# A change to a kernel

A Trainium2 kernel in Tile. Each change is traced through the code before it is run; then its result is given, and at the end why.

## The inputs

From the reference program:

~~~python
kernel_name = 'mk_xattn_seq_d1_seqx_r2_3ba68d'
~~~

The reference program's inputs, by name, type and shape:

~~~text
x: float32 [2, 2048, 512]
ctx_1024: float32 [2, 154, 512]
mask_BxS2_ik0: int32 [2, 154]
L0_xattn_ln0_w: float32 [512]
L0_xattn_ln0_b: float32 [512]
L0_xattn_qkv_w: float32 [1536, 512]
L0_xattn_sa_proj_w: float32 [512, 512]
L0_xattn_ln1_w: float32 [512]
L0_xattn_ln1_b: float32 [512]
L0_xattn_q_w: float32 [512, 512]
L0_xattn_k_w: float32 [512, 512]
L0_xattn_v_w: float32 [512, 512]
L0_xattn_ca_proj_w: float32 [512, 512]
L0_xattn_ln2_w: float32 [512]
L0_xattn_ln2_b: float32 [512]
L0_xattn_fc1_w: float32 [2048, 512]
L0_xattn_fc1_b: float32 [2048]
L0_xattn_fc2_w: float32 [512, 2048]
L0_xattn_fc2_b: float32 [512]
~~~

## The kernel

This version passes the check below. Parts that the changes do not touch are left out, as marked.

~~~python
import itertools
from contextlib import ExitStack
import concourse.bass as bass
import concourse.tile as tile
from concourse import mybir
from concourse._compat import with_exitstack
from concourse.masks import make_identity
F32 = mybir.dt.float32
F32R = mybir.dt.float32r
BF16 = mybir.dt.bfloat16
F16 = mybir.dt.float16
I32 = mybir.dt.int32
AF = mybir.ActivationFunctionType
ALU = mybir.AluOpType
AX = mybir.AxisListType
PSUM = bass.MemoryType.PSUM
P = 128
B, N, DIM = 2, 2048, 512
# ... lines 19 to 24 stand in the diff
BLK = 512
NBLK = N // BLK
TT = BLK // P
BLOCKS = [(b, n) for b in range(B) for n in range(NBLK)]
SCALE = HD ** -0.5
EPS = 1e-5
C1, C2 = 3.0, 11.0 / 128.0
GMAX = 40.0
KROWS = 3 * HD + 1
class Block:
    def __init__(self, ctx, tc, ins, out):
        self.ctx, self.tc, self.nc = ctx, tc, tc.nc
        self.i, self.out = ins, out
        nc = self.nc
        cp = ctx.enter_context(tc.tile_pool(name="const", bufs=1, reuse_waits="tile"))
        self.cp = cp
        self.ident = cp.tile([P, P], F32, name="ident")
        make_identity(nc, self.ident)
        self.nhalf = cp.tile([P, TT], F32, name="nhalf")
# ... lines 44 to 49 left out
    def split_chunk(self, stage, name, w, src, kc, c, n, tag="wst", bufs=None, eng=None,
                    hi_act=False):
        nc = self.nc
        st = stage.tile([P, n], F32, name=f"{name}_st_{kc}_{c}", tag=tag, bufs=bufs)
# ... lines 54 to 65 left out
    def norm(self, wk, xt, tag):
        nc = self.nc
        st = wk.tile([P, TT, 6], F32, f"st{tag}", "lnst")
# ... lines 69 to 80 left out
    def norm_T(self, wk, mm, z, which, tag):
# ... lines 82 to 84 left out
        for kc in range(KC):
# ... lines 86 to 96 left out
            nc.scalar.activation(zf, pt, AF.Identity,
                                 scale=self.lnp[:, 2 * which, kc:kc + 1],
                                 bias=self.lnp[:, 2 * which + 1, kc:kc + 1])
# ... lines 100 to 102 left out
    def split(self, pool, src, shape, tag):
        nc = self.nc
        hi = pool.tile(shape, F32R, name=f"h{tag}", tag="sph")
        lo = pool.tile(shape, F32R, name=f"l{tag}", tag="spl")
        nc.vector.tensor_copy(hi, src)
        nc.gpsimd.tensor_sub(lo, src, hi.bitcast(F32))
        return hi, lo
    def prod(self, pt, stat, mov, kcs=KC, start=True, stop=True):
        nc = self.nc
        k = 0
        for kc in range(kcs):
            for a, b in ((0, 0), (0, 1), (1, 0)):
                nc.tensor.matmul(pt, stat(kc)[a], mov(kc)[b], start=start and k == 0,
                                 stop=stop and k == 3 * kcs - 1)
                k += 1
class Work:
    TAGS = {"xt": 2, "z": 1, "zh": 2, "zl": 2, "g": 4, "gh": 3, "gl": 3}
    def __init__(self, pool, **bufs):
        self.pool, self.bufs = pool, {**self.TAGS, **bufs}
    def tile(self, shape, dtype, name, tag):
        return self.pool.tile(shape, dtype, name=name, tag=tag, bufs=self.bufs.get(tag, 2))
class Later:
    def __init__(self, lag):
        self.lag, self.queue = lag, []
    def add(self, f):
        self.queue.append(f)
        while len(self.queue) > self.lag:
            self.queue.pop(0)()
    def flush(self):
        while self.queue:
            self.queue.pop(0)()
class Fast:
    def __init__(self, ctx, blk):
        self.blk = blk
        tc, nc = blk.tc, blk.nc
        cp = ctx.enter_context(tc.tile_pool(name="fconst", bufs=1, side="right"))
# ... lines 139 to 146 stand in the diff
            for s, c in ((0, C1), (1, C2)):
                nc.gpsimd.memset(self.csq[HD * i:HD * (i + 1), s, i:i + 1], c)
        self.sel = cp.tile([P, 47], F32, name="sel")
        nc.vector.memset(self.sel, 0.0)
        nc.vector.memset(self.sel[:, 15:16], 1.0)
        nc.vector.memset(self.sel[:, 31:32], 1.0)
        self.QS = tc.dram_tile([B, 2, DIM, N], F16, name="QS")
        self.KS = tc.dram_tile([B, 2, DIM, N], F16, name="KS")
        self.G = tc.dram_tile([B, HEADS, N], F16, name="G")
        self.RD = tc.dram_tile([B, HEADS, N], F32, name="RD")
        self.SA = tc.dram_tile([B, HEADS, NBLK, HD, BLK], F32, name="SA")
    def split16(self, pool, pt, scale, n, tag, htag="gh"):
# ... lines 159 to 162 left out
        nc.vector.scalar_tensor_tensor(hl[:, 1, :], pt, scale, hl[:, 0, :], ALU.mult, ALU.subtract)
        nc.gpsimd.tensor_mul(sq, hl[:, 0, :], hl[:, 0, :])
        return hl, sq
    def norms(self, pt, s, sqs):
        for f in range(KC):
            self.blk.nc.tensor.matmul(pt[HD * f:HD * (f + 1), :], self.csq[:, s, :], sqs[f], start=True, stop=True,
                                      tile_position=(0, HD * f))
    def put_norms(self, dst, src):
        for f in range(KC):
            self.blk.nc.sync.dma_start(dst[4 * f:4 * f + 4], src[HD * f:HD * f + 4])
    def project(self, V):
        blk, tc, nc, ins = self.blk, self.blk.tc, self.blk.nc, self.blk.i
        with ExitStack() as es:
            wp = es.enter_context(tc.tile_pool(name="f1w", bufs=1, reuse_waits="tile"))
            sp = es.enter_context(tc.tile_pool(name="f1s", bufs=2, reuse_waits="tile"))
            wk = Work(sp, xt=1, g=3)
            ps = es.enter_context(tc.tile_pool(name="f1p", bufs=6, space=PSUM, reuse_waits="tile"))
            pn = es.enter_context(tc.tile_pool(name="f1n", bufs=1, space=PSUM, reuse_waits="tile"))
            mm = lambda name: ps.tile([P, BLK], F32, name=name, tag="mm")
            blocks = [(b, n) for b in range(B) for n in range(NBLK)]
            zs, xs = {}, {}
            def load(i):
                b, n = blocks[i]
                xs[i] = wk.tile([P, TT, DIM], F32, f"xfa{i}", "xt")
                for tt in range(TT):
                    r = n * BLK + tt * P
                    nc.sync.dma_start(xs[i][:, tt, :], ins["x"][b, r:r + P, :])
            def prep(i):
                zs[i] = blk.norm_T(wk, None if i else mm, blk.norm(wk, xs[i], f"fa{i}"), 0, f"fa{i}")
# ... lines 192 to 200 left out
            for i, (b, n) in enumerate(blocks):
# ... lines 202 to 204 left out
                if n == 0:
                    gq = sp.tile([P, N], F32, name=f"gq{b}", tag="gq", bufs=1)
                    km = sp.tile([P, NBLK + 1], F32, name=f"km{b}", tag="km")
# ... lines 208 to 212 left out
                for s, D in ((0, self.QS), (1, self.KS)):
                    nms.append(pn.tile([P, BLK], F32, name=f"n{t}_{s}", tag=f"n{s}"))
# ... lines 215 to 217 left out
                        pt = ps.tile([P, BLK], F32, name=f"pq{t}_{s}{f}", tag="mm")
# ... lines 219 to 228 left out
                    pt = ps.tile([P, BLK], F32, name=f"pv{t}_{tt}", tag="mm")
# ... lines 230 to 239 left out
                g16 = sp.tile([P, N], F16, name=f"g16{b}", tag="g16", bufs=1)
# ... lines 241 to 247 left out
        self.st[i] = K, Q
# ... lines 249 to 258 left out
    def attend(self, V, at):
        blk, tc, nc = self.blk, self.blk.tc, self.blk.nc
        with ExitStack() as es:
            qp = es.enter_context(tc.tile_pool(name="f2q", bufs=1, reuse_waits="tile"))
            sp = es.enter_context(tc.tile_pool(name="f2s", bufs=2, reuse_waits="tile"))
            pss = es.enter_context(tc.tile_pool(name="f2ps", bufs=2, space=PSUM, reuse_waits="tile"))
            psa = es.enter_context(tc.tile_pool(name="f2pa", bufs=1, space=PSUM, reuse_waits="tile"))
            NK, NQ, GRP, RING = N // P, N // 512, 3, 6
            ring = qp.tile([P, RING * NQ, 512], F32, name="ring")
            self.alloc_operands(qp, 1)
            st, sums = {"rest": []}, []
            LAST = B * HEADS - 1
            def bank(name, i):
                return psa.tile([P, 512], F32, name=name, tag=f"bank{i % 2}")
            def weigh(i, k):
                b, h = divmod(i, HEADS)
                r = slice(h * HD, (h + 1) * HD)
                c = (i * NK + k) % RING * NQ
                pk = ring[:, c:c + NQ, :]
                if k == 0:
                    st["av"] = bank(f"av{i}", i)
                    st["d"] = sp.tile([P, NQ, 512], F32, name=f"acc{i}", tag="acc")
                    st["p"] = sp.tile([P, NQ, 512], F32, name=f"accp{i}", tag="accp", bufs=1)
                    st["pd"] = st["pp"] = None
                av = st["av"]
                for q in range(NQ):
                    nc.tensor.matmul(av[32 * q:32 * q + 32, :], V[b][:, k, r], pk[:, q, :],
                                     start=k == 0, stop=k == NK - 1, tile_position=(0, 32 * q))
                w = "p" if k in (1, 3, 5, 8, 10, 12) else "d"
                e = nc.gpsimd if w == "p" else nc.vector
                if i == LAST and k >= NK - 2:
                    st["rest"].append(pk)
                elif st["p" + w] is None:
                    st["p" + w] = pk
                else:
                    e.tensor_add(st[w], st["p" + w], pk)
                    st["p" + w] = st[w]
                if k == NK - 1:
                    ao = sp.tile([P, 512], F32, name=f"ao{i}", tag="ao", bufs=1)
                    nc.vector.tensor_copy(ao, av)
                    nc.sync.dma_start(self.SA[b, h].rearrange("q d c -> (q d) c"), ao)
                    if i < LAST:
                        nc.vector.tensor_add(st["d"], st["d"], st["p"])
                        sums.append((i, [st["d"]]))
                    else:
                        sums.append((i, [st["d"], st["p"]] + st["rest"]))
            def total():
                i, accs = sums.pop(0)
                b, h = divmod(i, HEADS)
                den = bank(f"den{i}", i)
                for j, acc in enumerate(accs):
                    for q in range(NQ):
                        nc.tensor.matmul(den[32 * q:32 * q + 32, :], self.sel[:, 15 - h:47 - h], acc[:, q, :],
                                         start=j == 0, stop=j == len(accs) - 1, tile_position=(0, 32 * q))
                if h == 0:
                    st["den"] = sp.tile([P, 512], F32, name=f"dens{b}", tag="dens", bufs=1)
                    nc.vector.tensor_copy(st["den"], den)
                    return
                nc.vector.tensor_add(st["den"], st["den"], den)
                if h == HEADS - 1:
                    rd = st["den"]
                    nc.vector.reciprocal(rd, rd)
                    for q in range(NQ):
                        (nc.scalar if b else nc.sync).dma_start(self.RD[b, :, q * 512:(q + 1) * 512],
                                                                rd[32 * q:32 * q + HEADS, :])
# ... lines 324 to 333 left out
            for c in range(B * HEADS * NK * NQ):
# ... lines 335 to 343 left out
                if not group:
                    st["s"] = pss.tile([P, GRP, 512], F32, name=f"s{c}", tag="s")
# ... lines 346 to 354 left out
    def load_sa(self, pool, i):
        nc = self.blk.nc
        b, n = divmod(i, NBLK)
        tok = slice(n * BLK, (n + 1) * BLK)
        sa = pool.tile([P, KC, BLK], F32, name=f"sa3_{i}", tag="sa")
        rd = self.f3r.tile([P, KC, BLK], F32, name=f"rd3_{i}", tag="rd")
        for j in range(4):
            js = slice(j * HD, (j + 1) * HD)
            nc.sync.dma_start(sa[js], self.SA[b, j::4, n].rearrange("f d c -> d f c"))
            nc.sync.dma_start(rd[js], self.RD[b, j::4, tok].rearrange("(o f) t -> o f t", o=1)
                              .to_broadcast([HD, KC, BLK]))
        return sa, rd
    def split_sa(self, i, sa, rd):
        nc, sp = self.blk.nc, self.f3r
        ah = sp.tile([P, KC, BLK], F32R, name=f"ah3_{i}", tag="ah")
        al = sp.tile([P, KC, BLK], F32R, name=f"al3_{i}", tag="al")
        for f in range(KC):
            nc.vector.tensor_mul(sa[:, f, :], sa[:, f, :], rd[:, f, :])
            nc.vector.tensor_copy(ah[:, f, :], sa[:, f, :])
            (nc.vector if f % 2 else nc.gpsimd).tensor_sub(al[:, f, :], sa[:, f, :], ah[:, f, :].bitcast(F32))
        return ah, al
    def query(self, wk, banks, W, x1, A):
# ... lines 377 to 383 stand in the diff
                nc.sync.dma_start(X[i], rows(ins["x"], i))
            def proj(i):
                xt, (ah, al) = X[i], A.pop(i)
                for tt in range(TT):
                    pt = mm(f"pb3_{i}{tt}")
                    blk.prod(pt, lambda kc: (ah[:, kc, tt * P:(tt + 1) * P], al[:, kc, tt * P:(tt + 1) * P]),
                             lambda kc: [a[:, kc, :] for a in W["sa"]])
                    nc.vector.tensor_add(xt[:, tt, :], xt[:, tt, :], pt)
                T[i] = blk.norm(wk, xt, f"q3_{i}")
            def turn(i):
                T[i] = blk.norm_T(wk, mm, T[i], 1, f"q3_{i}")
            def queries(i, mm):
                b, n = BLOCKS[i]
                tok = slice(n * BLK, (n + 1) * BLK)
                zh, zl = T.pop(i)
                nm, sqs = banks.tile(f"n3_{i}", "den"), []
# ... lines 400 to 406 stand in the diff
                    pt = mm(f"pq3_{i}{f}")
                    for k in range(0, KC, 2):
                        blk.prod(pt, lambda kc: [w[:, k + kc, f * P:(f + 1) * P] for w in W["q"]],
                                 lambda kc: (zh[:, k + kc, :], zl[:, k + kc, :]), 2, k == 0, k == 2)
                        if k == 0:
                            yield
                    hl, sq = self.split16(sp, pt, SCALE, BLK, f"q3_{i}_{f}")
                    nc.sync.dma_start(self.QS[b, :, f * P:(f + 1) * P, tok].rearrange("s p t -> p s t"), hl)
                    sqs.append(sq)
                    later.add(close if f == KC - 1 else lambda: None)
                    yield
            later = Later(1)
            n = len(BLOCKS)
            load_x(0)
            A[1] = self.load_sa(sp, 1)
            for i in range(n + 2):
                if i + 1 < n:
                    load_x(i + 1)
                if i + 2 < n:
                    A[i + 2] = self.load_sa(sp, i + 2)
                if i < n:
                    proj(i)
                if i + 1 < n:
                    A[i + 1] = self.split_sa(i + 1, *A[i + 1])
                if i < n:
                    nc.sync.dma_start(rows(x1, i), X.pop(i))
                if i - 2 == n - 1:
                    self.load_q2(wk, 0)
# ... lines 435 to 448 stand in the diff
                if 0 <= i - 1 < n:
                    turn(i - 1)
            later.flush()
# ... lines 452 to 468 stand in the diff
                nc.vector.tensor_scalar_mul(dst, dst, -10000.0)
# ... lines 470 to 475 stand in the diff
            HW = DIM // 2
            sqs = []
            for wn, c in (("k", 0), ("k", 1), ("v", 0), ("v", 1)):
                w = blk.alloc_weight(sp, "fkv", KC, HW)
                for kc in range(KC):
                    blk.split_chunk(sp, f"f{wn}{c}", w, ins[f"{wn}_wT"][:, :, c * HW:(c + 1) * HW], kc, 0, HW,
                                    eng=nc.gpsimd)
                for _ in range(12):
# ... lines 484 to 496 stand in the diff
                    pt = bank[0](f"pk2{f}")[:, :B * S2]
                    blk.prod(pt, lambda kc: [a[:, kc, g * P:(g + 1) * P] for a in w],
                             lambda kc: (ch[:, kc, :], cl[:, kc, :]))
                    hl, sq = self.split16(sp, pt, 1.0, B * S2, f"k2{f}")
                    sqs.append(sq)
                    for i in range(4):
                        for s, o in ((0, 0), (1, 1), (0, 2)):
                            nc.sync.dma_start(K2[o * HD:(o + 1) * HD, 4 * f + i, :],
                                              hl[i * HD:(i + 1) * HD, s, :])
                    yield
            nm = bank[0]("nk2")[:, :B * S2]
# ... lines 508 to 522 stand in the diff
        tok = slice(n * BLK, (n + 1) * BLK)
        for half in range(2):
            hs = slice(half * HEADS // 2, (half + 1) * HEADS // 2)
            fs = slice(half * DIM // 2, (half + 1) * DIM // 2)
            q2 = wk.tile([KROWS, HEADS // 2, BLK], F16, f"q4_{i}{half}", ("zh", "z", "zh")[(2 * i + half) % 3])
            for s, at in ((0, 0), (0, 1), (1, 2)):
                nc.sync.dma_start(q2[at * HD:(at + 1) * HD],
# ... lines 530 to 562 stand in the diff
                r = wk.tile([P, BLK], F32, f"r4_{i}", "g")
                nc.vector.reciprocal(r, den)
                rd = rds.pop(i)
                for j in range(4):
                    nc.sync.dma_start(RD2[i, j], r[32 * j:32 * j + KC, :])
# ... lines 568 to 596 stand in the diff
                if half == 0:
                    pb[0] = banks.tile(f"pb4_{i}{tt}", "mm")
                blk.prod(pb[0], lambda kc: (ah[:, 2 * half + kc, tt * P:(tt + 1) * P],
                                            al[:, 2 * half + kc, tt * P:(tt + 1) * P]),
                         lambda kc: [a[:, 2 * half + kc, :] for a in wc], KC // 2, half == 0, half == 1)
                if half == 1:
                    nc.vector.tensor_add(xt[:, tt, :], xt[:, tt, :], pb[0])
                    if tt == TT - 1:
                        nc.sync.dma_start(rows(x2, i), xt)
            wc = blk.alloc_weight(wp, "fca", KC, DIM)
# ... lines 607 to 634 stand in the diff
                    if (i, f) in at:
                        at[i, f]()
            tail()
            for tt in range(TT):
                for half in range(2):
                    proj(n - 1, tt, half)
    def verdict(self):
        blk, tc, nc = self.blk, self.blk.tc, self.blk.nc
        for b in range(B):
            nc.vector.tensor_reduce(self.fl[:, B + b:B + b + 1], self.nq2[:, b, :], AX.X, ALU.max)
        nc.vector.tensor_add(self.fl[:, B:], self.fl[:, B:], self.km2)
        with tc.tile_pool(name="fv", bufs=1) as cp:
            m = cp.tile([P, 1], F32, name="vm")
            nc.vector.tensor_reduce(m, self.fl, AX.X, ALU.max)
            FD = tc.dram_tile([P, 1], F32, name="FD")
            nc.sync.dma_start(FD, m)
            r = cp.tile([1, P], F32, name="vr")
            nc.sync.dma_start(r, FD.rearrange("h o -> o h"))
            v = cp.tile([1, P], F32, name="vv")
# ... lines 654 to 658 left out
def general_attention(blk, x1, tag):
    tc, nc, ins = blk.tc, blk.nc, blk.i
# ... lines 661 to 663 left out
    with ExitStack() as es:
        vp = es.enter_context(tc.tile_pool(name=f"{tag}v", bufs=1, reuse_waits="tile"))
        V = [vp.tile([P, N // P, DIM], F32, name=f"{tag}V{b}") for b in range(B)]
        with ExitStack() as e1:
            wp = e1.enter_context(tc.tile_pool(name=f"{tag}w1", bufs=1, reuse_waits="tile"))
            sp = e1.enter_context(tc.tile_pool(name=f"{tag}s1", bufs=2, reuse_waits="tile"))
            ps = e1.enter_context(tc.tile_pool(name=f"{tag}p1", bufs=4, space=PSUM, reuse_waits="tile"))
            wh, wl = blk.split_weight(wp, sp, f"{tag}qkv", ins["qkv_wT"], KC, 3 * DIM, 512)
            for b in range(B):
                for n in range(NBLK):
                    t = f"{tag}a{b}_{n}"
                    xt = sp.tile([P, TT, DIM], F32, name=f"x{t}", tag="xt")
                    nc.sync.dma_start(xt, ins["x"][b, n * BLK:(n + 1) * BLK, :].rearrange("(t p) d -> p t d", p=P))
                    mm = lambda name: ps.tile([P, BLK], F32, name=name, tag="mm")
                    zh, zl = blk.norm_T(Work(sp), mm, blk.norm(Work(sp), xt, t), 0, t)
                    for f in range(8):
                        pt = ps.tile([P, BLK], F32, name=f"pq{t}_{f}", tag="mm")
# ... lines 681 to 687 left out
                        pt = ps.tile([P, BLK], F32, name=f"pv{t}_{tt}", tag="mm")
# ... lines 689 to 691 left out
        with ExitStack() as e2:
            qp = e2.enter_context(tc.tile_pool(name=f"{tag}q2", bufs=2, reuse_waits="tile"))
            pss = e2.enter_context(tc.tile_pool(name=f"{tag}ps", bufs=1, space=PSUM, reuse_waits="tile"))
            pst = e2.enter_context(tc.tile_pool(name=f"{tag}pt", bufs=2, space=PSUM, reuse_waits="tile"))
            for b in range(B):
                for h in range(HEADS):
# ... lines 698 to 702 left out
                    ot = qp.tile([P, N // P, HD], F32, name=f"o{t}", tag="o")
# ... lines 704 to 728 left out
    with ExitStack() as es:
        wp = es.enter_context(tc.tile_pool(name=f"{tag}w3", bufs=1, reuse_waits="tile"))
        sp = es.enter_context(tc.tile_pool(name=f"{tag}s3", bufs=1, reuse_waits="tile"))
        ps = es.enter_context(tc.tile_pool(name=f"{tag}p3", bufs=4, space=PSUM, reuse_waits="tile"))
        W = {}
        for n in ("sa", "q", "k", "v", "ca"):
            W[n] = blk.split_weight(wp, sp, f"{tag}{n}", ins[f"{n}_wT"], KC, DIM, 512)
        ch, cl = blk.split_weight(wp, sp, f"{tag}c", ins["ctxT"], KC, B * S2, B * S2)
        K2 = wp.tile([P, KC, B * S2], F32, name=f"{tag}K2")
        for f in range(KC):
            pt = ps.tile([P, B * S2], F32, name=f"{tag}pk{f}", tag="mm")
# ... lines 740 to 742 left out
        V2 = wp.tile([KT2, B, 2, DIM], F32, name=f"{tag}V2")
# ... lines 744 to 746 left out
                pt = ps.tile([KT2, DIM], F32, name=f"{tag}pv{b}{j}", tag="mm")
# ... lines 748 to 750 left out
        mi = wp.tile([P, B * S2], mybir.dt.int32, name=f"{tag}mi")
        nc.sync.dma_start(mi, ins["mask"].rearrange("(o b) s -> o (b s)", o=1).to_broadcast([P, B * S2]))
        bias = wp.tile([P, B, S2], F32, name=f"{tag}bias")
# ... lines 754 to 756 left out
        for b in range(B):
            for n in range(NBLK):
                t = f"{tag}c{b}_{n}"
                xt = sp.tile([P, TT, DIM], F32, name=f"x{t}", tag="xt")
# ... lines 761 to 764 left out
                def add_proj(src, w):
                    aT = sp.tile([P, KC, BLK], F32, name=f"aT{t}{w}", tag="aT")
                    for kc in range(KC):
                        pt = ps.tile([P, BLK], F32, name=f"pa{t}{w}{kc}", tag="mm")
# ... lines 769 to 771 left out
                    ah, al = blk.split(sp, aT, [P, KC, BLK], f"{t}{w}")
                    for tt in range(TT):
                        pt = ps.tile([P, DIM], F32, name=f"pb{t}{w}{tt}", tag="mm")
# ... lines 775 to 779 left out
                mm = lambda name: ps.tile([P, BLK], F32, name=name, tag="mm")
                zh, zl = blk.norm_T(wk, mm, blk.norm(wk, xt, t), 1, t)
                q2 = sp.tile([P, KC, BLK], F32, name=f"q2{t}", tag="q2")
                for f in range(KC):
                    pt = ps.tile([P, BLK], F32, name=f"pq{t}{f}", tag="mm")
# ... lines 785 to 787 left out
                ca = sp.tile([P, TT, DIM], F32, name=f"ca{t}", tag="sa")
                for tt in range(TT):
                    for h in range(HEADS):
                        u = f"{t}_{tt}_{h}"
                        r, f = HD * (h % 4), h // 4
                        s = ps.tile([P, S2], F32, name=f"s{u}", tag="mm")
                        nc.tensor.matmul(s, q2[r:r + HD, f, tt * P:(tt + 1) * P],
                                         K2[r:r + HD, f, b * S2:(b + 1) * S2], start=True, stop=True)
                        sb = sp.tile([P, S2], F32, name=f"sb{u}", tag="sb", bufs=2)
                        nc.vector.tensor_add(sb, s, bias[:, b, :])
                        m = sp.tile([P, 4], F32, name=f"m{u}", tag="m", bufs=2)
                        nc.vector.tensor_reduce(m[:, 0:1], sb, AX.X, ALU.max)
                        nc.vector.tensor_scalar_mul(m[:, 1:2], m[:, 0:1], -1.0)
                        p = sp.tile([P, S2], F32, name=f"p{u}", tag="p", bufs=2)
                        nc.scalar.activation(p, sb, AF.Exp, bias=m[:, 1:2], accum_out=m[:, 2:3])
                        nc.vector.reciprocal(m[:, 3:4], m[:, 2:3])
                        pt = ps.tile([KT2, 2, P], F32, name=f"pp{u}", tag="mm")
                        for j in range(2):
                            nc.tensor.transpose(pt[:, j, :], p[:, j * KT2:(j + 1) * KT2], blk.ident)
                        pT = sp.tile([KT2, 2, P], F32, name=f"pT{u}", tag="pT", bufs=2)
                        nc.scalar.copy(pT, pt)
                        o = ps.tile([P, HD], F32, name=f"o{u}", tag="o", bufs=2)
                        for j in range(2):
                            nc.tensor.matmul(o, pT[:, j, :], V2[:, b, j, h * HD:(h + 1) * HD],
                                             start=j == 0, stop=j == 1)
                        nc.vector.tensor_scalar_mul(ca[:, tt, h * HD:(h + 1) * HD], o, m[:, 3:4])
# ... lines 814 to 824 stand in the diff
def rows(a, i):
    b, n = BLOCKS[i]
    return a[b, n * BLK:(n + 1) * BLK, :].rearrange("(t p) d -> p t d", p=P)
class Mlp:
    def __init__(self, blk, wk, early, mm, banks, x, tag):
        self.blk, self.wk, self.mm, self.banks, self.x, self.tag = blk, wk, mm, banks, x, tag
        nc, ins = blk.nc, blk.i
        self.early, self.late = early, None
        self.W, self.T = {}, {}
    def weight(self, pool, j, c):
        blk, t = self.blk, f"{self.tag}w{j}{c}"
        src = blk.i["fc1_wT"][:, :, c * DIM:(c + 1) * DIM] if j == 1 else blk.i["fc2_wT"][:, 4 * c:4 * c + 4, :]
        self.W[j, c] = w = blk.alloc_weight(pool, t, KC, DIM)
        for kc in range(KC):
            blk.split_chunk(self.wk.pool, t, w, src, kc, 0, DIM, "g", 4, blk.nc.gpsimd if j == 1 else None)
    def begin(self):
        blk = self.blk
# ... lines 842 to 846 left out
        blk.nc.sync.dma_start(self.b2, blk.i["fc2_b"].to_broadcast([P, DIM]))
    def load(self, i):
        self.T[i] = xt = self.wk.tile([P, TT, DIM], F32, f"x{self.tag}5_{i}", "xt")
        self.blk.nc.sync.dma_start(xt, rows(self.x, i))
    def prep(self, i):
        xt, t = self.T[i], f"{self.tag}5_{i}"
        z = self.blk.norm(self.wk, xt, t)
        self.T[i] = (xt, self.blk.norm_T(self.wk, None if i > 1 else self.mm, z, 2, t))
        for tt in range(TT):
            self.blk.nc.gpsimd.tensor_add(xt[:, tt, :], xt[:, tt, :], self.b2)
    def steps(self):
        blk, wk, nc, out = self.blk, self.wk, self.blk.nc, self.blk.out
        later = Later(2)
# ... lines 860 to 866 stand in the diff
                    self.weight(self.late, 1, c + 1)
                    self.weight(self.late, 2, c + 1)
                w1, w2 = self.W[1, c], self.W[2, c]
                if f == 4 and i + 1 < len(BLOCKS):
                    self.load(i + 1)
                if f == 8 and i + 1 < len(BLOCKS):
                    self.prep(i + 1)
                pt = self.mm(f"ph{t}_{f}")
                blk.prod(pt, lambda kc: [w[:, kc, fc * P:(fc + 1) * P] for w in w1],
                         lambda kc: (zh[:, kc, :], zl[:, kc, :]))
                g = wk.tile([P, BLK], F32, f"g{t}_{f}", "g")
                nc.scalar.activation(g, pt, AF.Gelu, bias=self.b1[:, f:f + 1])
                gh = wk.tile([P, BLK], F32R, f"gh{t}_{f}", "gh")
                gl = wk.tile([P, BLK], F32R, f"gl{t}_{f}", "gl")
                nc.vector.tensor_copy(gh, g)
                nc.vector.tensor_sub(gl, g, gh.bitcast(F32))
                def second(f=f, fc=fc, w2=w2, gh=gh, gl=gl, ot=ot):
                    for tt in range(TT):
# ... lines 885 to 898 left out
def block_kernel(ctx: ExitStack, tc: tile.TileContext, ins, out):
    blk = Block(ctx, tc, ins, out)
    nc = tc.nc
    x1 = tc.dram_tile([B, N, DIM], F32, name="x1")
    x2 = tc.dram_tile([B, N, DIM], F32, name="x2")
    with ExitStack() as left, ExitStack() as right:
        fast = Fast(right, blk)
        pool = lambda es, name, side=None: es.enter_context(
            tc.tile_pool(name=name, bufs=1, side=side, reuse_waits="tile"))
        W = {}
        with ExitStack() as v1, ExitStack() as v0:
            V = [pool(es, f"fv{b}", side).tile([P, N // P, DIM], F32, name=f"V{b}")
                 for b, es, side in ((0, v0, "right"), (1, v1, None))]
            fast.st = {}
            fast.alloc_operands(pool(v1, "f2o"), 0)
            fast.project(V)
            later_w = ExitStack()
            ctx_steps = []
            def weights(bank):
# ... lines 918 to 924 stand in the diff
                        W[n] = blk.split_weight(wp, st, f"f{n}", blk.i[f"{n}_wT"], KC, DIM, DIM, eng=nc.gpsimd)
            now = [None]
            def context(bank):
                now[0] = bank
                if not ctx_steps:
                    ctx_steps.append(fast.context(now))
                next(ctx_steps[0], None)
            def early(bank):
                now[0] = bank
                for _ in ctx_steps[0]:
                    pass
                fast.f3r = pool(later_w, "f3r", "right")
                A[0] = fast.split_sa(0, *fast.load_sa(fast.f3r, 0))
            A = {}
            at = {(HEADS, 4): weights, (2 * HEADS - 6, 0): early}
            for k in range(80):
                at[HEADS + 2 + k // 10, 6 + k % 10] = context
            fast.attend(V, at)
        wk = Work(pool(left, "work"))
        banks = Banks(left.enter_context(tc.tile_pool(name="banks", bufs=1, space=PSUM, reuse_waits="tile")))
        fast.q2 = {}
        first = fast.query(wk, banks, W, x1, A)
        later_w.close()
        m = Mlp(blk, wk, pool(left, "f5w"), banks.cycle("mm"), banks, x2, "f")
        steps = m.steps()
        last = len(BLOCKS) - 1
# ... lines 951 to 958 stand in the diff
        for _ in steps:
            pass
    ok = tc.nc.values_load(fast.ok, min_val=0, max_val=1)
    with tc.If(ok < 1):
        x3 = tc.dram_tile([B, N, DIM], F32, name="x3")
        general_attention(blk, x3, "g")
        with ExitStack() as es:
            pool = lambda name, **k: es.enter_context(tc.tile_pool(name=name, bufs=1, **k))
            banks = Banks(pool("gbanks", space=PSUM))
            m = Mlp(blk, Work(pool("gwork")), pool("g5w"), banks.cycle("mm", "av", "mm", "den"), banks, x3, "g")
            m.begin()
            m.load(0)
            m.prep(0)
            m.late = pool("g6w")
            for _ in m.steps():
                pass
def kernel(**inputs):
# ... lines 976 to 1004 left out
    ins = {n: nc.dram_tensor(f"in_{n}", a.shape, mybir.dt.from_np(a.dtype), kind="ExternalInput").ap()
# ... lines 1006 to 1011 left out
~~~

## The check

Each version is built for the chip and then run in the instruction-level simulator with its race detector on. The run must end, and the outputs must be finite and agree with the reference within bounds. A version can fail by a data race, a semaphore race, a deadlock, NaN or inf, wrong values, a read of memory that it has not written, or a refusal by the build. The simulator fills memory that was never written with NaN and refuses most reads of bytes that still belong to an earlier tile. Tile gives a tile its slot at its first write; tiles of one tag take their slots in the order in which the code first writes them, while other ready work may be reordered; a deadlock over slots is found when the kernel is built.

## Change 1, to the kernel above

~~~diff
--- before.py
+++ after.py
@@ -19,6 +19,7 @@
 HEADS, HD = 16, 32
 S2 = 154
 KT2 = S2 // 2
+REST = S2 - 32
 HIDDEN = 4 * DIM
 KC = DIM // P
 NFT = HIDDEN // P
@@ -139,8 +140,7 @@
         self.fl = cp.tile([P, 2 * B], F32, name="fl")
         self.nq2 = cp.tile([P, B, NBLK], F32, name="nq2")
         self.km2 = cp.tile([P, B], F32, name="km2")
-        self.bias = cp.tile([KT2, B, 2], F32, name="mbias")
-        self.hbias = cp.tile([KT2, B, HEADS, 2], F32, name="hbias")
+        self.bias = cp.tile([P, B, 2], F32, name="mbias")
         self.csq = cp.tile([P, 2, HD], BF16, name="csq")
         nc.vector.memset(self.csq, 0.0)
         for i in range(4):
@@ -377,7 +377,7 @@
         blk, tc, nc, ins = self.blk, self.blk.tc, self.blk.nc, self.blk.i
         with ExitStack() as es:
             sp = es.enter_context(tc.tile_pool(name="f3s", bufs=2, reuse_waits="tile"))
-            mm = banks.cycle("s", "mm", "s", "av", "s", "mm", "s")
+            mm = banks.cycle("s", "mm", "s", "s", "av", "s", "mm")
             T, X = {}, {}
             def load_x(i):
                 X[i] = wk.tile([P, TT, DIM], F32, f"x3_{i}", "xt")
@@ -400,7 +400,7 @@
                 def close():
                     self.norms(nm, 0, sqs)
                     g16 = sp.tile([P, BLK], F16, name=f"g3_{i}", tag="g16")
-                    nc.vector.tensor_scalar_mul(g16, nm, -1.0)
+                    nc.vector.tensor_scalar(g16, nm, self.km2[:, b:b + 1], -1.0, ALU.add, ALU.mult)
                     nc.vector.tensor_reduce(self.nq2[:, b, n:n + 1], nm, AX.X, ALU.max)
                     self.put_norms(self.G[b, :, tok], g16)
                 for f in range(KC):
@@ -435,14 +435,13 @@
                     parts = queries(i - 2, banks.cycle("mm", "av"))
                     for _ in range(4):
                         next(parts)
-                    p3 = wk.tile([P, TT, DIM], F32, "p3_first", "xt")
-                    tags = itertools.chain("g g g g gl gl gl gh".split())
-                    alloc = lambda name: (p3[:KT2, j, :] if name.endswith("2") else
-                                          wk.tile([P, BLK], F32, name, next(tags))[:KT2])
-                    first = []
-                    for j in range(4):
-                        first.append(self.scores(banks, alloc, 0, 0, j))
+                    p01 = wk.tile([P, 2, 2, BLK], F32, "p4_first", "xt")
+                    p2 = wk.tile([P, BLK], F32, "p4_rest", "g")
+                    first, steps = self.scores(banks, lambda name, k: p01[:, k] if k < 2 else p2, 0, 0)
+                    for step in steps:
+                        step()
                         next(parts, None)
+                    next(parts, None)
                 elif 0 <= i - 2:
                     for _ in queries(i - 2, mm):
                         pass
@@ -452,17 +451,20 @@
             return first
     def context(self, bank):
         blk, tc, nc, ins = self.blk, self.blk.tc, self.blk.nc, self.blk.i
-        K2, V2, km, bias = self.K2, self.V2, self.km2, self.bias
+        K2, V2, Vt, km, bias = self.K2, self.V2, self.Vt, self.km2, self.bias
         nc.gpsimd.memset(K2[3 * HD:], 1.0)
+        nc.gpsimd.memset(Vt, 0.0)
         with ExitStack() as e1:
             sp = e1.enter_context(tc.tile_pool(name="f3i", bufs=1, side="right", reuse_waits="tile"))
-            mi = sp.tile([KT2, B, S2], I32, name="mi")
+            mi = sp.tile([P, B, S2], I32, name="mi")
             nc.sync.dma_start(mi.rearrange("p b s -> p (b s)"),
-                              ins["mask"].rearrange("(o b) s -> o (b s)", o=1).to_broadcast([KT2, B * S2]))
-            mk = sp.tile([KT2, B, 2], I32, name="mk")
-            nc.sync.dma_start(mk, ins["mask"].rearrange("b (j p) -> p b j", p=KT2))
-            mf = sp.tile([KT2, B, S2], F32, name="mf")
-            mx = sp.tile([KT2, B], F32, name="mx")
+                              ins["mask"].rearrange("(o b) s -> o (b s)", o=1).to_broadcast([P, B * S2]))
+            mk = sp.tile([P, B, 2], I32, name="mk")
+            nc.sync.dma_start(mk[:, :, 0], ins["mask"][:, :P].rearrange("b p -> p b"))
+            for j in range(4):
+                nc.sync.dma_start(mk[HD * j:HD * (j + 1), :, 1], ins["mask"][:, REST:].rearrange("b p -> p b"))
+            mf = sp.tile([P, B, S2], F32, name="mf")
+            mx = sp.tile([P, B], F32, name="mx")
             for dst, src in ((mf, mi), (bias, mk)):
                 nc.vector.tensor_copy(dst, src)
                 nc.vector.tensor_scalar(dst, dst, -1.0, 1.0, ALU.mult, ALU.add)
@@ -470,6 +472,8 @@
             nc.vector.tensor_reduce(mx, mf, AX.X, ALU.max)
             for b in range(B):
                 nc.vector.tensor_scalar_sub(bias[:, b, :], bias[:, b, :], mx[:, b:b + 1])
+            for j in range(4):
+                nc.gpsimd.memset(bias[HD * j:HD * j + P - REST, :, 1], -30000.0)
             ch, cl = blk.split_weight(sp, sp, "fc", ins["ctxT"], KC, B * S2, B * S2)
             for _ in range(3):
                 yield
@@ -484,13 +488,21 @@
                     yield
                 if wn == "v":
                     for b in range(B):
-                        for j in range(2):
-                            o = b * S2 + j * KT2
-                            pt = bank[0](f"pv2{b}{j}{c}")[:KT2, :HW]
-                            blk.prod(pt, lambda kc: (ch[:, kc, o:o + KT2], cl[:, kc, o:o + KT2]),
-                                     lambda kc: [a[:, kc, :] for a in w])
-                            nc.vector.tensor_copy(V2[:, b, j, c * HW:(c + 1) * HW], pt)
-                            yield
+                        o = b * S2
+                        pt = bank[0](f"pv2{b}{c}")[:, :HW]
+                        blk.prod(pt, lambda kc: (ch[:, kc, o:o + P], cl[:, kc, o:o + P]),
+                                 lambda kc: [a[:, kc, :] for a in w])
+                        nc.vector.tensor_copy(V2[:, b, c * HW:(c + 1) * HW], pt)
+                        yield
+                        o += REST
+                        pt = bank[0](f"pvt{b}{c}")[:HD, :HW]
+                        blk.prod(pt, lambda kc: (ch[:, kc, o:o + HD], cl[:, kc, o:o + HD]),
+                                 lambda kc: [a[:, kc, :] for a in w])
+                        for j in range(4):
+                            js = slice(HD * j, HD * (j + 1))
+                            nc.vector.tensor_copy(Vt[js, b, 2 * c:2 * c + 2, js],
+                                                  pt.rearrange("p (f c) -> p f c", c=P)[:, :, js])
+                        yield
                     continue
                 for g in range(KC // 2):
                     f = c * KC // 2 + g
@@ -508,15 +520,6 @@
             self.norms(nm, 1, sqs)
             for b in range(B):
                 nc.vector.tensor_reduce(km[:, b:b + 1], nm[:, b * S2:(b + 1) * S2], AX.X, ALU.max)
-            KD = tc.dram_tile([B, HEADS], F32, name="KD")
-            self.put_norms(KD.rearrange("b h -> h b"), km)
-            kb = sp.tile([KT2, B, HEADS], F32, name="kb")
-            nc.sync.dma_start(kb.rearrange("p b h -> p (b h)"),
-                              KD.rearrange("(o b) h -> o (b h)", o=1).to_broadcast([KT2, B * HEADS]))
-            for b in range(B):
-                for j in range(2):
-                    nc.vector.tensor_scalar(self.hbias[:, b, :, j], kb[:, b, :], -1.0, bias[:, b, j:j + 1],
-                                            ALU.mult, ALU.add)
     def load_q2(self, wk, i):
         nc = self.blk.nc
         b, n = BLOCKS[i]
@@ -530,33 +533,42 @@
                                   self.QS[b, s, fs, tok].rearrange("(h d) t -> d h t", d=HD))
             nc.sync.dma_start(q2[3 * HD:], self.G[b, hs, tok].rearrange("(o h) t -> o h t", o=1))
             self.q2[i, half] = q2
-    def scores(self, banks, alloc, i, f, j):
-        nc, b, h = self.blk.nc, BLOCKS[i][0], 4 * f + j
-        u = f"4_{i}_{h}"
-        p = [alloc(f"p{u}{k}") for k in range(3)]
-        for k in range(2):
-            o = b * S2 + k * KT2
-            s = banks.tile(f"s{u}{k}", "s")[:KT2]
-            nc.tensor.matmul(s, self.K2[:, h, o:o + KT2], self.q2[i, f // 2][:, h % 8, :], start=True, stop=True)
-            nc.scalar.activation(p[k], s, AF.Exp, bias=self.hbias[:, b, h, k:k + 1])
-        (nc.vector if j % 2 else nc.gpsimd).tensor_add(p[2], p[0], p[1])
-        return p
+    def scores(self, banks, alloc, i, f):
+        nc, b = self.blk.nc, BLOCKS[i][0]
+        u = f"4_{i}{f}"
+        q2 = self.q2[i, f // 2]
+        p = [alloc(f"p{u}{k}", k) for k in range(3)]
+        def first(k):
+            s = banks.pair(f"s{u}{k}")
+            for j in range(2):
+                h = 4 * f + 2 * k + j
+                nc.tensor.matmul(s[:, j, :], self.K2[:, h, b * S2:b * S2 + P], q2[:, h % 8, :], start=True, stop=True)
+            nc.scalar.activation(p[k], s, AF.Exp, bias=self.bias[:, b, 0:1])
+        def rest():
+            s = banks.tile(f"st{u}", "mm")
+            for j in range(4):
+                h = 4 * f + j
+                nc.tensor.matmul(s[HD * j:HD * (j + 1), :], self.K2[:, h, b * S2 + REST:(b + 1) * S2], q2[:, h % 8, :],
+                                 start=True, stop=True, tile_position=(0, HD * j))
+            nc.scalar.activation(p[2], s, AF.Exp, bias=self.bias[:, b, 1:2])
+        return p, [lambda: first(0), lambda: first(1), rest]
     def cross(self, wk, banks, x1, x2, first, at, tail):
         blk, tc, nc, ins = self.blk, self.blk.tc, self.blk.nc, self.blk.i
-        K2, V2, bias = self.K2, self.V2, self.bias
+        V2, Vt = self.V2, self.Vt
         RD2 = tc.dram_tile([B * NBLK, 4, KC, BLK], F32, name="RD2")
         with ExitStack() as es:
             wp = es.enter_context(tc.tile_pool(name="f4w", bufs=1, side="right", reuse_waits="tile"))
             sp = es.enter_context(tc.tile_pool(name="f4s", bufs=1, side="right", reuse_waits="tile"))
-            A, rds = {}, {}
-            def scores(i, f, j):
-                return self.scores(banks, lambda name: sp.tile([KT2, BLK], F32, name=name, tag="p", bufs=21), i, f, j)
+            A, rds, cas = {}, {}, {}
+            def alloc(name, k):
+                shape = [P, 2, BLK] if k < 2 else [P, BLK]
+                return sp.tile(shape, F32, name=name, tag=f"p{k // 2}", bufs=6 if k < 2 else 3)
             def total(i, f, pp):
                 if f == 0:
-                    A[i] = banks.tile(f"den4_{i}", "den"), []
-                den, cas = A[i]
+                    A[i] = banks.tile(f"den4_{i}", "den")
+                den = A[i]
                 for j in range(4):
-                    nc.tensor.matmul(den[HD * j:HD * (j + 1), :], self.sel[:KT2, 15 - f:47 - f], pp[j][2],
+                    nc.tensor.matmul(den[HD * j:HD * (j + 1), :], self.sel[:, 15 - f:47 - f], pp[j // 2][:, j % 2, :],
                                      start=f == 0, stop=f == KC - 1, tile_position=(0, HD * j))
                 if f < KC - 1:
                     return
@@ -568,29 +580,36 @@
                 for j in range(4):
                     nc.sync.dma_start(rd[j * HD:(j + 1) * HD], RD2[i, j].rearrange("(o f) t -> o f t", o=1)
                                       .to_broadcast([HD, KC, BLK]))
-                A[i] = rd, cas
+                A[i] = rd
             def weigh(i, f, pp, k):
                 b, n = BLOCKS[i]
                 if k == 0:
+                    if f == 0:
+                        cas[i] = []
                     av[0] = banks.tile(f"av4_{i}{f}", "av")
-                for j in range(4):
-                    h = 4 * f + j
-                    nc.tensor.matmul(av[0][HD * j:HD * (j + 1), :], V2[:, b, k, h * HD:(h + 1) * HD],
-                                     pp[j][k], start=k == 0, stop=k == 1, tile_position=(0, HD * j))
-                if k == 1:
-                    ca = wk.tile([P, BLK], F32, f"ca4_{i}{f}", ("gh", "gl")[f % 2])
-                    nc.vector.tensor_copy(ca, av[0])
-                    A[i][1].append(ca)
+                    for j in range(4):
+                        h = 4 * f + j
+                        js = slice(HD * j, HD * (j + 1))
+                        nc.tensor.matmul(av[0][js], V2[:, b, h * HD:(h + 1) * HD], pp[j // 2][:, j % 2, :],
+                                         start=True, stop=False, tile_position=(0, HD * j))
+                    for j in range(4):
+                        js, p = slice(HD * j, HD * (j + 1)), pp[j // 2]
+                        (nc.vector if j % 2 else nc.gpsimd).tensor_add(p[js, j % 2, :], p[js, j % 2, :], pp[2][js])
+                    return
+                nc.tensor.matmul(av[0], Vt[:, b, f, :], pp[2], start=False, stop=True)
+                ca = wk.tile([P, BLK], F32, f"ca4_{i}{f}", ("gh", "gl")[f % 2])
+                nc.vector.tensor_copy(ca, av[0])
+                cas[i].append(ca)
             def normal(i):
-                rd, cas = A.pop(i)
+                rd, ca = A.pop(i), cas.pop(i)
                 ah = wk.tile([P, KC, BLK], F32R, f"ah4_{i}", "zl")
                 al = sp.tile([P, KC, BLK], F32R, name=f"al4_{i}", tag="al")
                 xt = sp.tile([P, TT, DIM], F32, name=f"x4_{i}", tag="x4")
                 nc.sync.dma_start(xt, rows(x1, i))
                 for f in range(KC):
-                    nc.vector.tensor_mul(cas[f], cas[f], rd[:, f, :])
-                    nc.vector.tensor_copy(ah[:, f, :], cas[f])
-                    nc.gpsimd.tensor_sub(al[:, f, :], cas[f], ah[:, f, :].bitcast(F32))
+                    nc.vector.tensor_mul(ca[f], ca[f], rd[:, f, :])
+                    nc.vector.tensor_copy(ah[:, f, :], ca[f])
+                    nc.gpsimd.tensor_sub(al[:, f, :], ca[f], ah[:, f, :].bitcast(F32))
                 X[i] = ah, al, xt
             def proj(i, tt, half):
                 ah, al, xt = X[i]
@@ -607,28 +626,31 @@
             for kc in range(KC):
                 blk.split_chunk(wk.pool, "fca", wc, ins["ca_wT"], kc, 0, DIM, "g", 4)
             n = len(BLOCKS)
-            X, av, pb, prev = {}, [None], [None], None
+            X, av, pb, groups = {}, [None], [None], [None, None]
             for i in range(n + 1):
-                for f in range(KC if i < n else 2):
+                for f in range(KC if i < n else 3):
                     slots = [[] for _ in range(4)]
+                    old, prev = groups
                     if prev:
-                        slots[0].append(lambda a=prev: total(*a))
-                        slots[1].append(lambda a=prev: weigh(*a, 0))
-                        slots[2].append(lambda a=prev: weigh(*a, 1))
-                    for k, tt, j, half in ((i - 1, 0, 2, 0), (i - 1, 0, 3, 1), (i - 1, 1, 0, 0), (i - 1, 1, 3, 1),
-                                           (i - 2, 2, 0, 0), (i - 2, 2, 3, 1), (i - 2, 3, 0, 0), (i - 2, 3, 1, 1)):
-                        if f == (tt + 2) % KC and k >= 0:
-                            slots[j].append(lambda a=(k, tt, half): proj(*a))
-                    pp = []
+                        slots[0].append(lambda a=prev: weigh(*a, 0))
+                        slots[1].append(lambda a=prev: weigh(*a, 1))
+                    if old:
+                        slots[2].append(lambda a=old: total(*a))
+                    for tt in range(TT):
+                        k = i - (1 if tt == 0 else 2)
+                        if f == (tt + 3) % KC and k >= 0:
+                            slots[1].append(lambda a=(k, tt, 0): proj(*a))
+                            slots[3].append(lambda a=(k, tt, 1): proj(*a))
+                    pp, steps = None, []
+                    if i < n:
+                        pp, steps = self.scores(banks, alloc, i, f) if i or f else (first, [])
                     for j in range(4):
-                        if i < n:
-                            pp.append(scores(i, f, j) if i or f else first[j])
-                        for p in slots[j]:
+                        for p in steps[j:j + 1] + slots[j]:
                             p()
-                    prev = (i, f, pp) if i < n else None
-                    if f == 1 and i > 0:
+                    groups = [prev, (i, f, pp) if i < n else None]
+                    if f == 2 and i > 0:
                         normal(i - 1)
-                    if f == 1 and i < n:
+                    if f == 2 and i < n:
                         rds[i] = wk.tile([P, KC, BLK], F32, f"rd4_{i}", "xt")
                     if f == 1 and i + 1 < n:
                         self.load_q2(wk, i + 1)
@@ -814,11 +836,20 @@
                 add_proj(ca, "ca")
                 nc.sync.dma_start(rows(x1), xt)
 class Banks:
-    TAGS = {"s": 4, "mm": 2, "av": 1, "den": 1}
+    TAGS = {"mm": 2, "av": 1, "den": 1}
     def __init__(self, pool):
-        self.pool = pool
+        self.pool, self.half = pool, None
+    def pair(self, name):
+        return self.pool.tile([P, 2, BLK], F32, name=name, tag="s", bufs=2)
     def tile(self, name, tag):
-        return self.pool.tile([P, BLK], F32, name=name, tag=tag, bufs=self.TAGS[tag])
+        if tag != "s":
+            return self.pool.tile([P, BLK], F32, name=name, tag=tag, bufs=self.TAGS[tag])
+        if self.half is None:
+            pair = self.pair(name)
+            self.half = pair[:, 1, :]
+            return pair[:, 0, :]
+        half, self.half = self.half, None
+        return half
     def cycle(self, *tags):
         turn = itertools.cycle(tags)
         return lambda name: self.tile(name, next(turn))
@@ -860,7 +891,7 @@
         for i in range(len(BLOCKS)):
             t = f"{self.tag}5_{i}"
             xt, (zh, zl) = self.T.pop(i)
-            ot = [self.banks.tile(f"o{t}_{tt}", "s") for tt in range(TT)]
+            ot = [o[:, k, :] for o in (self.banks.pair(f"o{t}_{j}") for j in range(2)) for k in range(2)]
             for f in range(NFT):
                 c, fc = divmod(f, 4)
                 if i == 0 and fc == 2 and c < 3:
@@ -918,7 +949,8 @@
                 v0.close()
                 kp = pool(right, "fk2", "right")
                 fast.K2 = kp.tile([KROWS, HEADS, B * S2], F16, name="K2st")
-                fast.V2 = kp.tile([KT2, B, 2, DIM], F32, name="V2")
+                fast.V2 = kp.tile([P, B, DIM], F32, name="V2")
+                fast.Vt = kp.tile([P, B, KC, P], F32, name="Vt")
                 wp = pool(later_w, "f3w", "right")
                 with tc.tile_pool(name="f3t", bufs=2, side="right", reuse_waits="tile") as st:
                     for n in ("sa", "q"):
@@ -951,8 +983,8 @@
         def tail():
             for _ in range(2):
                 next(steps)
-        fast.cross(wk, banks, x1, x2, first, {(last - 2, 2): m.begin, (last, 1): lambda: m.load(0),
-                                       (last, 2): lambda: m.prep(0)}, tail)
+        fast.cross(wk, banks, x1, x2, first, {(last - 2, 2): m.begin, (last, 2): lambda: m.load(0),
+                                       (last, 3): lambda: m.prep(0)}, tail)
         fast.verdict()
         right.close()
         m.late, m.mm = pool(left, "f6w"), banks.cycle("mm", "av", "mm", "den")
~~~

### Trace

1. Hunks in order.
 - `REST = S2 - 32` = 122. `self.bias` becomes [128, B, 2] and `hbias` goes.
 - Query's `mm` cycle is reordered over tags s/mm/av.
 - `g16` becomes -(nm + km2).
 - The first score group goes to `p4_first` (xt) and `p4_rest` (g).
 - `context`: mask tiles grow to 128 partitions, six duplicate rows per quadrant are set to -30000, `V2` is [128, B, DIM], `Vt` is block-diagonal, and the KD round trip goes.
 - `scores` becomes three steps, using PSUM pairs and one `mm` tile.
 - `cross`: `weigh`, `total` and `normal` are re-timed; tags p0 (6) and p1 (3) are new.
 - `Banks.pair`, tag s, two slots of two banks. `Mlp.ot` is taken from pairs.
 - `load`/`prep` move one f later.

2. PSUM size. A pair is 2 x 512 x 4 = 4096 B, two banks. 2 pairs + mm 2 + av 1 + den 1 = 4+2+1+1 = 8 banks, exactly full. Each matmul writes `s[:, j, :]`, one bank. The Exp reads both banks at once; the Trainium skill's advanced-details page allows one instruction to read several PSUM banks on trn2.

3. Can the held half in `Banks.tile` stall a slot? The cycle gives s(1a) mm s(1b) s(2a) av s(2b) mm. Pair 3a needs pair 1, whose halves are both written and drained earlier in code order. If query ends with an odd half, no printed fast-path code takes another "s" through `tile` before `cross`, which calls `pair`. The abandoned half has no later accessor, so pair A frees after its last read, and `first(0)`, `first(1)` get their slots.

4. The first group. `parts` yields 8 times (two per f): four nexts before, then `for step in steps` gives three, and the extra `next(parts, None)` one: 8, as before. During next 5 and 6 f=2 holds an mm tile; `rest` then takes "mm" with two slots, and f=3 is on av. `p4_first` is 2*2*512 floats, the xt size of 4*512, and x3_7 has been popped at i=7.

5. Keys. `first(k)` covers 0..127; `rest` takes 122..153 into quadrant j. Rows 32j..32j+5 duplicate keys 122..127. P-REST = 6, and `memset(bias[HD * j:HD * j + P - REST, :, 1], -30000.0)` makes their exp 0. It follows the vector subtraction on the same tile, so Tile orders it. `mk[..., 0]` covers all partitions and the four `mk[HD*j...,:,1]` DMAs cover column 1: no NaN byte reaches `bias`.

6. Was the km bound lost with hbias? `tensor_scalar(g16, nm, self.km2[:, b:b + 1], -1.0, ALU.add, ALU.mult)` gives -(nm+km). nm and km both come from `norms`, head 4f+i on row 32f+i, so rows match. The F16 rounding is one value per head and token, common to all keys, and cancels in the quotient. `early` drains `ctx_steps` before `query`, so km2 is written; all 128 rows are written, since each `norms` matmul fills 32. nm is the only PSUM tensor input.

7. Vt. `memset(Vt, 0.0)` covers it all, then block [js, b, 2c:2c+2, js] receives pt viewed [32, 2, 128] sliced to [32, 2, 32]; shapes match. Column 128f+32j is head 4f+j of that half. The copies read PSUM rows 0–31 and write SBUF quadrant j; there is one tensor input, so no two-input quadrant clause applies. Context yields in this block stay at four per v chunk.

8. The av accumulation: could the starts erase each other? Four M=32 matmuls with start=True write quadrants 0..3; the Trainium skill's PSUM page says a first matmul clears the bank in the quadrants it writes only. Then `matmul(av[0], Vt[:, b, f, :], pp[2], start=False, stop=True)` covers all 128 rows with every bit set, and adds. PSUM writes of TensorE land in issue order. Output row 32j+d sums only rows js of pp[2], because Vt is zero elsewhere.

9. Denominator. After the V2 matmuls read p, `tensor_add(p[js, j % 2, :], ..., pp[2][js])` folds the tail into quadrant j. Both inputs start at 32j in SBUF. This write-after-read is tracked. `total` runs a trip later and sums over all 128 partitions: head + tail, each key once. Numerator used p before the fold, so no double count.

10. Schedule. (0,1): weigh (0,0). (0,2): total (0,0), A[0] made. (1,0): weigh (0,3), cas[0] has four. (1,1): total (0,3) pops rds[0], set at (0,2). (1,2): total (1,0) makes A[1], then normal(0). (1,3): proj(0,0). (2,0),(2,1),(2,2): proj(0,1..3), then normal(1). End i=8: f=0 weigh (7,3) and total (7,2); f=1 total (7,3); f=2 proj(6,3), normal(7); `tail`, then all proj(7). No group is missed.

11. SBUF slots. p0: groups t, t+1, t+2 live, 2 each = 6; p1 three, enough. Bytes 6*4096 + 3*2048 = 30720 against 21*2048 = 43008 before. gh: ca 0f0, 0f2, then 1f0 at (1,1) = 3; normal(0) at (1,2) frees two before 1f2 at (1,3). gl: 0f1, 0f3, 1f1 at (1,2) slot 1 = 3, also enough. zl: ah4_k ends at (k+2,2), the step in which normal(k+1) has just to write the next; never above two.
 V2+Vt is 4096+4096 B, equal to the old V2 at 8192.

12. Does the moved Mlp start collide? xt: rd4_6 is written (7,1) and read by (7,2); load(0) takes a slot at (7,2), rd4_7 the other at (8,1), freed by normal(7) before `tail`. prep at (7,3): zl holds ah4_6 plus the new one, and ah4_7 comes after proj(6,3). Indices 14 and 15 mod 3 give q2_7 zh twice: half 0 is done at (7,1), so prep has a zh slot; z is free since (6,3). Row 0 of x2 was stored at (2,2).

13. mm. proj holds pb from slot 1 to slot 3; `rest` in slot 2 takes the second mm tile. den: A[i] spans (i,2) to (i+1,1), the next begins at (i+1,2). `ot` pairs take both s slots after the last scores; each tt owns a whole bank. The evacuation of `ot` stands in left-out lines and is not judged.

14. Weighing. No fault was met in the printed lines. The riskiest new access is the whole-bank matmul into av after four quadrant starts, closed by `start=True, stop=False, tile_position=(0, HD * j)` covering all four quadrants first. Slot pressure on gh/gl is exact but closes with normal at f==2. Remaining doubt lies in unseen lines and cross-quadrant copies into Vt. The forecast is a pass.

Verdict before the run: it passes the check (chance of passing: 85 in 100).

### Result

The version passed the check.

## Why change 1 passed

A near version deadlocked:

~~~text
DeadlockException: Deadlock detected!
Tile xf5_2_14352 (needed by I-14353, InstDMACopy from kernel.py::881) is waiting for a slot of tag 'xt' of pool 'work' (bufs=2); all of that tag's slots are held by xf5_0_13296, xf5_1_13715.
Tile of5_0_3_13495 (needed by I-13681, InstMatmult from kernel.py::116) is waiting for a slot of tag 's' of pool 'banks' (bufs=2); all of that tag's slots are held by of5_0_1_13494, ptq3_7_3_11495.
Tile ghf5_0_3_13699 (needed by I-13701, InstTensorCopy from kernel.py::912) is waiting for a slot of tag 'gh' of pool 'work' (bufs=3); all of that tag's slots are held by ghf5_0_0_13511, ghf5_0_1_13530, ghf5_0_2_13668.
[cut]
~~~

From that version to this one:

~~~diff
--- before.py
+++ after.py
@@ -892,5 +892,5 @@
             t = f"{self.tag}5_{i}"
             xt, (zh, zl) = self.T.pop(i)
-            ot = [self.banks.tile(f"o{t}_{tt}", "s") for tt in range(TT)]
+            ot = [o[:, k, :] for o in (self.banks.pair(f"o{t}_{j}") for j in range(2)) for k in range(2)]
             for f in range(NFT):
                 c, fc = divmod(f, 4)
~~~

The easiest place to break is the half that `Banks.tile` keeps in `self.half`. The query phase draws "s" halves through `mm = banks.cycle("s", "mm", "s", "s", "av", "s", "mm")`, and the near version's message shows that it ended on an odd one: `ptq3_7_3` opened a pair and its second half stayed in `self.half`.

There, `self.banks.tile(f"o{t}_{tt}", "s")` handed that leftover half to output 0. Outputs 1 and 2 shared the pair `of5_0_1`, and output 3 opened a third pair, `of5_0_3`. Tag "s" has `bufs=2`, and the message names `of5_0_1` and `ptq3_7_3` as the holders. All four outputs accumulate across the whole `for f in range(NFT)` loop, and output 3's matmuls read the same `gh` and `gl` tiles, with three slots each, so outputs 0 to 2 cannot finish the loop without output 3 and neither pair can be released before `of5_0_3` gets a slot. The waits on `gh` and `xt` likely follow from that.

In this version `ot` comes from two `self.banks.pair(f"o{t}_{j}")` calls. Four halves fill exactly two slots, whatever `self.half` holds. The stale half is never taken, because `ot` calls `pair` and the later cycle `"mm", "av", "mm", "den"` has no "s", so the query pair is released after its last access in the query phase.

The deciding rule, in the code and the message: two slots, and a pair is held until the last access to either of its halves.

The trace in hindsight. The forecast was right. Step 3 decided it: it asked about an odd leftover half and closed it with "The abandoned half has no later accessor", which is true only because `ot` now calls `pair`. Step 13 counted the two pairs against the two "s" slots. Step 3 left the oddness conditional, and the near version's `ptq3_7_3` confirms that the half was left over.

The recounts agree: 8 banks, 30720 against 43008 bytes, and three `gh` and three `gl` tiles at the peak.

The evacuation of `ot`, left open in step 13, stands in left-out lines; the pass settles it for the simulator only. The doubt about the copies into `Vt` is settled there too; a run on a chip is not run.

To carry over. When an allocator hands out halves of a paired tile and remembers the unused half across phases, count the slots of each later consumer starting from an odd leftover. Four long-lived accumulators fit two pairs only if they start on a fresh pair.
